# A change to a kernel

A Trainium2 kernel in raw Bass. Each change is traced through the code before it is run; then its result is given, and at the end why.

## The inputs

The reference program's inputs, by name, type and shape:

~~~text
x: float32 [8, 256, 256]
ctx_1024: float32 [8, 77, 256]
mask_Bx1xSxS2_ff1: float32 [8, 1, 256, 77]
g_xattn: float32 [1]
g_ffn: float32 [1]
L0_xattn_wq_w: float32 [256, 256]
L0_xattn_wq_b: float32 [256]
L0_xattn_wk_w: float32 [256, 256]
L0_xattn_wk_b: float32 [256]
L0_xattn_wv_w: float32 [256, 256]
L0_xattn_wv_b: float32 [256]
L0_xattn_wo_w: float32 [256, 256]
L0_xattn_wo_b: float32 [256]
L0_ffn_router_w: float32 [256, 4]
L0_ffn_router_b: float32 [4]
L0_ffn_w1: float32 [4, 256, 1024]
L0_ffn_w3: float32 [4, 256, 1024]
L0_ffn_w2: float32 [4, 1024, 256]
~~~

## The kernel

This version passes the check below. Parts that the changes do not touch are left out, as marked.

~~~python
from contextlib import ExitStack
import numpy as np
import concourse.bass as bass
from concourse import mybir
from concourse.alu_op_type import AluOpType as ALU
ACT = mybir.ActivationFunctionType
F32 = mybir.dt.float32
F32R = mybir.dt.float32r
AX = mybir.AxisListType
P = 128
B, SQ, D = 8, 256, 256
SK = 77
H, DH = 16, 16
E, F = 4, 1024
T = B * SQ
NT = T // P
QT = SQ // P
DC = D // P
HG = H // DC
GK = HG * SK
BK = 4 * SK
# ... lines 22 to 29 stand in the diff
NTC = T // TC
MASKED = -1e9 * 4.0
EPS = 1e-5
def constants():
# ... lines 34 to 45 stand in the diff
        def sb(name, shape, dt=F32, stack=keep):
            return stack.enter_context(nc.sbuf_tensor(name, shape, dt))
        def sem(name):
            return keep.enter_context(nc.semaphore(name))
        xall = sb("xall", [P, NT, D])
        logits = sb("logits", [P, NT, E])
        gates = sb("gates", [P, NT, E])
        xt_hi = sb("xt_hi", [P, DC, T], F32R)
        xt_lo = sb("xt_lo", [P, DC, T], F32R)
        wa_hi = sb("wa_hi", [P, 3, 2048], F32R)
        wa_lo = sb("wa_lo", [P, 3, 2048], F32R)
        stage = sb("stage", [P, 2048])
        tanh_g = sb("tanh_g", [P, 2])
        gate_in = sb("gate_in", [P, 2])
        rbias = sb("rbias", [P, E])
        tie = sb("tie", [P, E, E])
        att = ExitStack()
        maskt = sb("maskt", [P, NT, SK], stack=att)
# ... lines 64 to 70 stand in the diff
        wos = sb("wos", [P, DC, D], stack=att)
        rws = sb("rws", [P, DC, E], stack=att)
        bqs = sb("bqs", [P, DC], stack=att)
        bks = sb("bks", [P, DC], stack=att)
        bvs = sb("bvs", [P, D], stack=att)
# ... lines 76 to 82 stand in the diff
        mv1 = sb("mv1", [P, NT, 2], stack=att)
        vareps1 = sb("vareps1", [P, NT], stack=att)
        rstd1 = sb("rstd1", [P, NT], stack=att)
        stats = sb("stats", [P, QT, 6], stack=att)
        mv = sb("mv", [P, QT, 2], stack=att)
        vareps = sb("vareps", [P, QT], stack=att)
        rstd = sb("rstd", [P, QT], stack=att)
        xn = sb("xn", [P, QT, D], stack=att)
        xn2 = sb("xn2", [P, QT, D], stack=att)
        xnT = sb("xnT", [P, DC, SQ], stack=att)
# ... lines 93 to 109 stand in the diff
        ld_rest = sem("ld_rest")
        cleared = sem("cleared")
        ctx_turned, ctx_copied = sem("ctx_turned"), sem("ctx_copied")
        keys_done, keys_copied = sem("keys_done"), sem("keys_copied")
        vals_done, vals_copied = sem("vals_done"), sem("vals_copied")
        bo_ready = sem("bo_ready")
        tanh_done = sem("tanh_done")
        stat_step, aggr_step, stat_done, rstd_done, norm_done = sem("stat_step"), sem("aggr_step"), sem("stat_done"), sem("rstd_done"), sem("norm_done")
        stat2_step, aggr2_step, stat2_done, rstd2_done, norm2_done = sem("stat2_step"), sem("aggr2_step"), sem("stat2_done"), sem("rstd2_done"), sem("norm2_done")
        xT_done, xT_copied = sem("xT_done"), sem("xT_copied")
# ... lines 120 to 125 stand in the diff
        av_done, rden_done, av_copied = sem("av_done"), sem("rden_done"), sem("av_copied")
        wo_done, x2_done = sem("wo_done"), sem("x2_done")
        x2T_done, x2T_copied = sem("x2T_done"), sem("x2T_copied")
        xhi_done, xlo_done = sem("xhi_done"), sem("xlo_done")
        lg_done, lg_copied = sem("lg_done"), sem("lg_copied")
        staged, w_hi_done, w_lo_done = sem("staged"), sem("w_hi_done"), sem("w_lo_done")
        out_written = sem("out_written")
        def wide(ap, n):
            return ap.unsqueeze(1).to_broadcast([ap.shape[0], n, ap.shape[1]])
        with nc.Block() as block:
            @block.sync
            def _(sp):
                for dst, src in ((xall[:, 0:QT, :], x[0:1].rearrange("b (t p) d -> p (b t) d", p=P)),
                                 (ident[:], ident_in)):
# ... lines 140 to 144 left out
                for dst, src in ((maskt[:], mask.rearrange("b o (t p) k -> p (b o t) k", p=P)),
                                 (xall[:, QT:, :], x[1:].rearrange("b (t p) d -> p (b t) d", p=P)),
                                 (wqs[:], wq.rearrange("(c p) n -> p c n", p=P)),
                                 (wos[:], wo.rearrange("(c p) n -> p c n", p=P)),
                                 (rws[:], rw.rearrange("(c p) n -> p c n", p=P))):
# ... lines 150 to 156 left out
            def _(act):
                act.dma_start(owner[:], owner_in.rearrange("p (c n) -> p c n", c=NC)).then_inc(ld_ctx, 16)
                act.dma_start(spread[:], spread_in).then_inc(ld_ctx, 16)
                act.dma_start(head_rows[:], head_rows_in).then_inc(ld_ctx, 16)
# ... lines 161 to 163 left out
                for dst, src in ((bvs[:], bv), (bos[:], bo), (rbias[:], rb), (gate_in[:, 0:1], g_xattn), (gate_in[:, 1:2], g_ffn)):
                    act.dma_start(dst, src.unsqueeze(0).to_broadcast([P, src.shape[0]])).then_inc(ld_ctx, 16)
                act.dma_start(tie[:], tie_in.rearrange("p (i j) -> p i j", i=E)).then_inc(ld_ctx, 16)
                act.wait_ge(ld_ctx, LD_CTX)
                act.activation(tanh_g[:], gate_in[:], ACT.Tanh).then_inc(tanh_done, 1)
                for g in range(DC):
                    act.wait_ge(keys_done, g + 1)
                    act.activation(kT[:, g, :].rearrange("p (h n) -> p h n", h=2), ps_scores[g][:, :, 0:4 * SK],
                                   ACT.Identity, bias=bks[:, g:g + 1]).then_inc(keys_copied, 1)
                def xT_copy(b):
                    act.wait_ge(xT_done, b + 1)
                    act.copy(xnT[:].rearrange("p c n -> p (c n)"), ps_misc[:]).then_inc(xT_copied, 1)
                def q_copy(b):
                    act.wait_ge(q_done, b + 1)
                    act.activation(qT[:, 0, :], ps_misc[:, 0:SQ], ACT.Identity, bias=bqs[:, 0:1]).then_inc(q_copied, 1)
                    act.activation(qT[:, 1, :], ps_misc[:, SQ:], ACT.Identity, bias=bqs[:, 1:2]).then_inc(q_copied, 1)
                def exponent(b, s, first):
                    act.wait_ge(shifted, NS * b + s + 1)
                    if not (first and s < 2):
                        act.wait_ge(turned, NS * b + s - 1)
# ... lines 184 to 219 stand in the diff
                body(1)
                for m in range(3):
                    act.wait_ge(staged, 16 * (m + 1))
                    act.copy(wa_hi[:, m], stage[:]).then_inc(w_hi_done, 1)
# ... lines 224 to 240 stand in the diff
                    if not (isinstance(b, int) and b == 0):
                        pool.wait_ge(scores_done, NS * (b - 1) + QT * (g + 1))
                    pool.tensor_tensor(kblock[:, g], wide(kT[:, g, bass.ds(b * SK, SK)], HG),
                                       head_rows[:].unsqueeze(2).to_broadcast([P, HG, SK]), ALU.mult).then_inc(kblock_done, 1)
                def bias_add(b):
                    pool.wait_ge(norm_done, 2 * b + 2)
# ... lines 247 to 254 stand in the diff
                        keys(b + 1, 1)
                pool.wait_ge(cleared, 1)
                rsqrt(0, 0, QT)
                pool.wait_ge(keys_copied, 2)
                keys(0, 0)
                keys(0, 1)
                pool.wait_ge(tanh_done, 1)
                pool.tensor_scalar(bos[:], bos[:], tanh_g[:, 0:1], 0.0, ALU.mult, ALU.add).then_inc(bo_ready, 1)
                pool.wait_ge(bo_ready, 1)
                bias_add(0)
                rsqrt(1, QT, NT)
                body(0, first=True)
                body(1)
                for m in range(3):
                    pool.wait_ge(w_hi_done, m + 1)
# ... lines 270 to 277 stand in the diff
                    dve.wait_ge(ld_first, 16 * 2)
                    dve.wait_ge(signal, value)
                def stats_of_x(t0, t1):
                    for t in range(t0, t1):
                        dve.bn_stats(stats1[:, t], xall[:, t]).then_inc(stat_step, 1)
                    dve.wait_ge(stat_step, t1)
                    for t in range(t0, t1):
                        dve.bn_aggr(mv1[:, t], stats1[:, t]).then_inc(aggr_step, 1)
                    dve.wait_ge(aggr_step, t1)
                    dve.tensor_scalar(vareps1[:, t0:t1], mv1[:, t0:t1, 1], EPS, None, ALU.add).then_inc(stat_done, 1)
                def norm(b):
                    if isinstance(b, int) and b < 2:
                        dve.wait_ge(rstd_done, b + 1)
                    if not (isinstance(b, int) and b == 0):
                        dve.wait_ge(xT_done, b)
                    for t in range(QT):
                        dve.tensor_scalar(xn[:, t], xall[:, bass.ds(b * QT + t, 1), :].rearrange("p o d -> p (o d)"),
                                          mv1[:, bass.ds(b * QT + t, 1), 0], rstd1[:, bass.ds(b * QT + t, 1)], ALU.subtract, ALU.mult).then_inc(norm_done, 1)
                def residual(b):
                    dve.wait_ge(wo_done, b + 1)
                    dve.wait_ge(biased, b + 1)
                    dve.scalar_tensor_tensor(out=xall[:, bass.ds(b * QT, QT), :], in0=ps_misc[:].rearrange("p (t d) -> p t d", t=QT),
                                             scalar=tanh_g[:, 0:1], in1=xall[:, bass.ds(b * QT, QT), :],
                                             op0=ALU.mult, op1=ALU.add).then_inc(x2_done, 1)
                def stat2(b):
                    wait_apart(x2_done, b + 1)
                    for t in range(QT):
                        st = dve.bn_stats(stats[:, t], xall[:, bass.ds(b * QT + t, 1), :].rearrange("p o d -> p (o d)"))
                    st.then_inc(stat2_step, 1)
                    wait_apart(stat2_step, b + 1)
                    for t in range(QT):
                        st = dve.bn_aggr(mv[:, t], stats[:, t])
                    st.then_inc(aggr2_step, 1)
                    dve.wait_ge(aggr2_step, b + 1)
                    if not (isinstance(b, int) and b == 0):
                        dve.wait_ge(rstd2_done, b)
                    dve.tensor_scalar(vareps[:], mv[:, :, 1], EPS, None, ALU.add).then_inc(stat2_done, 1)
                def norm2(b):
                    dve.wait_ge(rstd2_done, b + 1)
                    if not (isinstance(b, int) and b == 0):
                        dve.wait_ge(x2T_done, b)
                    for t in range(QT):
                        dve.tensor_scalar(xn2[:, t], xall[:, bass.ds(b * QT + t, 1), :].rearrange("p o d -> p (o d)"),
                                          mv[:, t, 0:1], rstd[:, t:t + 1], ALU.subtract, ALU.mult).then_inc(norm2_done, 1)
                def softmax(b, s, first):
                    n = NS * b + s
                    t = s % QT
                    sc = score[:, s % 2]
# ... lines 326 to 336 stand in the diff
                    dve.wait_ge(soft_step, 3 * n + 2)
# ... lines 338 to 386 stand in the diff
                    dve.wait_ge(ctx_turned, c + 1)
                    dve.tensor_copy(ctxT[:, c, :].rearrange("p (h n) -> p h n", h=2), ps_scores[c][:, :, 0:4 * SK]).then_inc(ctx_copied, 1)
# ... lines 389 to 398 stand in the diff
                body(0, first=True)
# ... lines 400 to 419 stand in the diff
                    mm.then_inc(xT_done, 1)
# ... lines 421 to 439 stand in the diff
                    g, t = s // QT, s % QT
                    if s == 0:
                        pe.wait_ge(q_copied, 2 * b + 2)
# ... lines 443 to 449 stand in the diff
                    mm.then_inc(scores_done, 1)
                def turn_p(b, s, first):
                    pe.wait_ge(exp_done, NS * b + s + 1)
                    if not (first and s == 0):
                        pe.wait_ge(turned_copied, 2 * (NS * b + s))
                    for c in range(NC):
# ... lines 456 to 520 stand in the diff
                    for b in range(B):
                        mm = pe.transpose(ps_scores[c][:, b // 4, (b % 4) * SK:(b % 4 + 1) * SK], ctxs[:, b, c * P:(c + 1) * P], ident[0:SK, 0:SK])
                    mm.then_inc(ctx_turned, 1)
                pe.wait_ge(ctx_copied, 2)
                for g in range(DC):
                    for h in range(2):
                        for c in range(DC):
                            mm = pe.matmul(ps_scores[g][:, h, 0:4 * SK], wks[:, c, g * P:(g + 1) * P], ctxT[:, c, h * 4 * SK:(h + 1) * 4 * SK],
                                           start=(c == 0), stop=(c == DC - 1))
                    mm.then_inc(keys_done, 1)
                turn_x(0, True)
                for i in range(2):
                    pe.wait_ge(keys_copied, i + 1)
                    for j in range(4):
                        for c in range(DC):
                            mm = pe.matmul(ps_scores[i][0:SK, j // 2, (j % 2) * D:(j % 2 + 1) * D], ctxT[:, c, (4 * i + j) * SK:(4 * i + j + 1) * SK],
                                           wvs[:, c, :], start=(c == 0), stop=(c == DC - 1))
# ... lines 538 to 551 stand in the diff
        wb_lo = sb("wb_lo", [P, 3, 2048], F32R, stack=ffn)
        act_g = sb("act_g", [P, TC], stack=ffn)
        hid = sb("hid", [P, TC], stack=ffn)
        hid_hi = sb("hid_hi", [P, 2, TC], F32R, stack=ffn)
        hid_lo = sb("hid_lo", [P, 2, TC], F32R, stack=ffn)
        rt_a = sb("rt_a", [P, NT, E, E], stack=ffn)
        rt_b = sb("rt_b", [P, NT, E, E], stack=ffn)
        rt_p = sb("rt_p", [P, NT, E], stack=ffn)
        rt_s = sb("rt_s", [P, NT], stack=ffn)
        ps_g = ffn.enter_context(nc.psum_tensor("ps_g", [P, 2, TC], F32))
        ps_u = ffn.enter_context(nc.psum_tensor("ps_u", [P, 2, TC], F32))
        ps_y = ffn.enter_context(nc.psum_tensor("ps_y", [P, 1, 4, D], F32))
        rt_step, rt_exp = sem("rt_step"), sem("rt_exp")
        up_done, silu_done, hid_done, hid_hi_done, hid_lo_done = sem("up_done"), sem("silu_done"), sem("hid_done"), sem("hid_hi_done"), sem("hid_lo_done")
        y_step, y_added = sem("y_step"), sem("y_added")
# ... lines 567 to 569 left out
        with nc.Block() as block:
            @block.sync
            def _(sp):
                for e in range(1, E):
# ... lines 574 to 578 left out
                for j in range(NTC):
                    sp.wait_ge(y_added, TPC * ((E - 1) * NTC + j + 1))
# ... lines 581 to 583 left out
            def _(act):
                def split(e):
                    for m in range(3):
# ... lines 587 to 590 left out
                        act.copy(sets[e % 2][m][0], stage[:]).then_inc(w_hi_done, 1)
# ... lines 592 to 594 left out
                for e in range(E):
                    with act.Fori(0, NTC) as j:
                        for f in range(FC):
# ... lines 598 to 606 left out
                            act.copy(hid_hi[:, f % 2], hid[:]).then_inc(hid_hi_done, 1)
                    if e + 2 < E:
                        split(e + 2)
            @block.vector
            def _(dve):
# ... lines 612 to 621 left out
                def over(ap):
                    return ap.unsqueeze(2).to_broadcast([P, NT, E])
                link(dve.tensor_reduce(rt_s[:], logits[:], AX.X, ALU.max))
                link(dve.tensor_tensor(rt_p[:], logits[:], over(rt_s[:]), ALU.subtract))
                dve.wait_ge(rt_exp, 1)
                link(dve.tensor_reduce(rt_s[:], rt_p[:], AX.X, ALU.add))
                link(dve.reciprocal(rt_s[:], rt_s[:]))
                link(dve.tensor_tensor(rt_p[:], rt_p[:], over(rt_s[:]), ALU.mult))
                other = rt_p[:].unsqueeze(2).to_broadcast([P, NT, E, E])
                own = rt_p[:].unsqueeze(3).to_broadcast([P, NT, E, E])
                link(dve.tensor_tensor(rt_a[:], other, own, ALU.is_equal))
                link(dve.tensor_tensor(rt_a[:], rt_a[:], tie[:].unsqueeze(1).to_broadcast([P, NT, E, E]), ALU.mult))
                link(dve.tensor_tensor(rt_b[:], other, own, ALU.is_gt))
                link(dve.tensor_tensor(rt_a[:], rt_a[:], rt_b[:], ALU.add))
                link(dve.tensor_reduce(gates[:], rt_a[:], AX.X, ALU.add))
                link(dve.tensor_scalar(gates[:], gates[:], 2.0, None, ALU.is_lt))
                link(dve.tensor_tensor(gates[:], gates[:], rt_p[:], ALU.mult))
                link(dve.tensor_reduce(rt_s[:], gates[:], AX.X, ALU.add))
                link(dve.reciprocal(rt_s[:], rt_s[:]))
                link(dve.tensor_scalar(rt_s[:], rt_s[:], tanh_g[:, 1:2], None, ALU.mult))
                link(dve.tensor_tensor(gates[:], gates[:], over(rt_s[:]), ALU.mult))
                split(1)
                for e in range(E):
                    with dve.Fori(0, NTC) as j:
                        for f in range(FC):
# ... lines 647 to 649 left out
                            dve.tensor_tensor(hid[:], act_g[:], ps_u[:, f % 2], ALU.mult).then_inc(hid_done, 1)
# ... lines 651 to 655 left out
                        for t in range(TPC):
                            tok = xall[:, bass.ds(j * TPC + t, 1), :].rearrange("p o d -> p (o d)")
                            dve.scalar_tensor_tensor(out=tok, in0=ps_y[:, 0, t], scalar=gates[:, bass.ds(j * TPC + t, 1), e:e + 1].rearrange("p o d -> p (o d)"),
                                                     in1=tok, op0=ALU.mult, op1=ALU.add).then_inc(y_added, 1)
                    if e + 2 < E:
                        split(e + 2)
            @block.tensor
            def _(pe):
                def down(e, j, f):
# ... lines 665 to 669 left out
                    for t in range(TPC):
                        hh, hl = (h[:, f % 2, t * P:(t + 1) * P] for h in (hid_hi, hid_lo))
                        for i, (a, w) in enumerate(((hh, w2h), (hh, w2l), (hl, w2h))):
                            mm = pe.matmul(ps_y[:, 0, t], a, w[:, f, :], start=(f == 0 and i == 0 and t % 2 == 0),
                                           stop=(f == FC - 1 and i == 2), skip_group_check=True)
                    mm.then_inc(y_step, 1)
                for e in range(E):
                    pe.wait_ge(w_lo_done, 3 * (e + 1))
                    with pe.Fori(0, NTC) as j:
                        for f in range(FC + 1):
                            if f < FC:
                                n = e * NTC * FC + j * FC + f
                                pe.wait_ge(hid_done, n - 1 if f >= 2 else e * NTC * FC + j * FC)
                                for m, dst in ((0, ps_g), (1, ps_u)):
                                    wh, wl = (s.rearrange("p (c n) -> p c n", c=DC)[:, :, f * P:(f + 1) * P] for s in sets[e % 2][m])
                                    k = 0
                                    for c in range(DC):
                                        xh, xl = (xx[:, c, bass.ds(j * TC, TC)] for xx in (xt_hi, xt_lo))
                                        for a, r in ((wh, xh), (wh, xl), (wl, xh)):
                                            mm = pe.matmul(dst[:, f % 2], a[:, c], r, start=(k == 0), stop=(k == 5))
                                            k += 1
                                mm.then_inc(up_done, 1)
# ... lines 692 to 695 left out
_CONST = ["ident", "head_rows", "owner", "spread", "tie"]
# ... lines 697 to 699 left out
def kernel(**inputs):
# ... lines 701 to 704 left out
    for name, a in [(n, inputs[n]) for n in _INS] + list(constants().items()):
        a = np.ascontiguousarray(a)
        arrays[f"in_{name}"] = a
        args.append(nc.dram_tensor(f"in_{name}", a.shape, mybir.dt.from_np(a.dtype), kind="ExternalInput").ap())
    result = nc.dram_tensor("out_x", (B, SQ, D), F32, kind="ExternalOutput").ap()
# ... lines 710 to 712 left out
~~~

## The check

Each version is built for the chip and then run in the instruction-level simulator with its race detector on. The run must end, and the outputs must be finite and agree with the reference within bounds. A version can fail by a data race, a semaphore race, a deadlock, NaN or inf, wrong values, a read of memory that it has not written, or a refusal by the build. The simulator fills memory that was never written with NaN and refuses most reads of bytes that still belong to an earlier tile.

## Change 1, to the kernel above

~~~diff
--- before.py
+++ after.py
@@ -22,8 +22,9 @@
 NC = -(-GK // P)
 ROWS = [min(P, GK - c * P) for c in range(NC)]
 HEAD0 = [c * P // SK for c in range(NC)]
-WIDTH = [((c * P + ROWS[c] - 1) // SK - HEAD0[c] + 1) * DH for c in range(NC)]
-VW = 48
+VH = DH + 1
+WIDTH = [((c * P + ROWS[c] - 1) // SK - HEAD0[c] + 1) * VH for c in range(NC)]
+VC = max(WIDTH)
 NS = 2 * QT
 FC = F // P
 TC = 512
@@ -34,12 +35,14 @@
     row = np.arange(NC * P)
     ident = np.eye(P, dtype=np.float32)
     head_rows = (np.arange(P)[:, None] // DH == np.arange(HG)[None]).astype(np.float32)
-    owner = (row[:, None] // SK == np.arange(P)[None] // DH).astype(np.float32)
-    owner = owner.reshape(NC, P, P).transpose(1, 0, 2).reshape(P, NC * P)
+    owner = np.zeros((P, NC, VC), np.float32)
+    for c in range(NC):
+        rows, cols = c * P + np.arange(ROWS[c])[:, None], HEAD0[c] * VH + np.arange(WIDTH[c])[None]
+        owner[:ROWS[c], c, :WIDTH[c]] = rows // SK == cols // VH
     spread = (row[None] % SK == np.arange(SK)[:, None]).astype(np.float32)
     tie = (np.arange(E)[None, :] < np.arange(E)[:, None]).astype(np.float32).reshape(1, E * E)
     tie = np.repeat(tie, P, 0)
-    return {"ident": ident, "head_rows": head_rows, "owner": np.ascontiguousarray(owner), "spread": spread, "tie": tie}
+    return {"ident": ident, "head_rows": head_rows, "owner": owner.reshape(P, NC * VC), "spread": spread, "tie": tie}
 def flamingo_block(nc, x, ctx_in, mask, g_xattn, g_ffn, wq, bq, wk, bk, wv, bv, wo, bo,
                    rw, rb, w1, w3, w2, ident_in, head_rows_in, owner_in, spread_in, tie_in, out):
     with ExitStack() as keep:
@@ -64,7 +67,7 @@
         ctxs = sb("ctxs", [SK, B, D], stack=att)
         ctxT = sb("ctxT", [P, DC, B * SK], stack=att)
         kT = sb("kT", [P, DC, B * SK], stack=att)
-        vals = sb("vals", [SK, B, D], stack=att)
+        vals = sb("vals", [SK, B, H * VH], stack=att)
         wqs = sb("wqs", [P, DC, D], stack=att)
         wks = sb("wks", [P, DC, D], stack=att)
         wvs = sb("wvs", [P, DC, D], stack=att)
@@ -76,7 +79,7 @@
         bos = sb("bos", [P, D], stack=att)
         ident = sb("ident", [P, P], stack=att)
         head_rows = sb("head_rows", [P, HG], stack=att)
-        owner = sb("owner", [P, NC, P], stack=att)
+        owner = sb("owner", [P, NC, VC], stack=att)
         spread = sb("spread", [SK, NC * P], stack=att)
         half = sb("half", [P, NT], stack=att)
         stats1 = sb("stats1", [P, NT, 6], stack=att)
@@ -93,17 +96,18 @@
         xn2T = sb("xn2T", [P, DC, SQ], stack=att)
         qT = sb("qT", [P, DC, SQ], stack=att)
         kblock = sb("kblock", [P, DC, HG, SK], stack=att)
-        vblock = sb("vblock", [P, NC, DC, P], stack=att)
+        vblock = sb("vblock", [P, NC, B, DC, VC], stack=att)
         score = sb("score", [P, 2, HG, SK], stack=att)
         zero_at = sb("zero_at", [P, HG, SK], stack=att)
         top = sb("top", [P, HG], stack=att)
         prob = sb("prob", [P, 2, HG * SK], stack=att)
-        probT = sb("probT", [P, DC, NC, SQ], stack=att)
-        rden = sb("rden", [P, SQ], stack=att)
-        ctxn = sb("ctxn", [P, DC, SQ], stack=att)
+        probT = sb("probT", [P, 2, NC, P], stack=att)
+        rden = sb("rden", [P, HG], stack=att)
+        ctxn = sb("ctxn", [P, QT, H, DH], stack=att)
+        ctxnT = sb("ctxnT", [P, DC, SQ], stack=att)
         ps_scores = [att.enter_context(nc.psum_tensor(f"ps_scores{i}", [P, 2, 512], F32)) for i in range(2)]
         ps_probT = att.enter_context(nc.psum_tensor("ps_probT", [P, 2, 512], F32))
-        ps_av = att.enter_context(nc.psum_tensor("ps_av", [P, 2, SQ], F32))
+        ps_av = att.enter_context(nc.psum_tensor("ps_av", [P, HG, VH], F32))
         ps_misc = att.enter_context(nc.psum_tensor("ps_misc", [P, 512], F32))
         ld_first = sem("ld_first")
         ld_ctx = sem("ld_ctx")
@@ -120,6 +124,7 @@
         q_done, q_copied = sem("q_done"), sem("q_copied")
         kblock_done = sem("kblock_done")
         vspread_done, vblock_done = sem("vspread_done"), sem("vblock_done")
+        ctxT_done, ctxT_copied = sem("ctxT_done"), sem("ctxT_copied")
         biased = sem("biased")
         scores_done, masked, soft_step, shifted = sem("scores_done"), sem("masked"), sem("soft_step"), sem("shifted")
         exp_done, turned, turned_copied = sem("exp_done"), sem("turned"), sem("turned_copied")
@@ -184,36 +189,31 @@
                     act.activation(prob[:, s % 2, :], score[:, s % 2].rearrange("p h k -> p (h k)"), ACT.Exp,
                                    scale=0.25).then_inc(exp_done, 1)
                 def probT_copy(b, s, first):
-                    g, t = s // QT, s % QT
-                    act.wait_ge(turned, NS * b + s + 1)
-                    if not first:
-                        act.wait_ge(av_done, 2 * b + g - 1)
-                    act.copy(probT[:, g, 0:4, t * P:(t + 1) * P],
-                             ps_probT[:, 0, :].rearrange("p (c n) -> p c n", c=4)).then_inc(turned_copied, 1)
-                    act.copy(probT[0:ROWS[4], g, 4, t * P:(t + 1) * P], ps_probT[0:ROWS[4], 1, 0:P]).then_inc(turned_copied, 1)
-                def x2T_copy(b, first):
-                    act.wait_ge(x2T_done, b + 1)
-                    if not first:
-                        act.wait_ge(xlo_done, b)
-                        act.wait_ge(lg_done, b)
-                    act.copy(xn2T[:].rearrange("p c n -> p (c n)"), ps_misc[:]).then_inc(x2T_copied, 1)
-                    act.wait_ge(x2T_copied, b + 1)
-                    act.copy(xt_hi[:, :, bass.ds(b * SQ, SQ)], xn2T[:]).then_inc(xhi_done, 1)
+                    n = NS * b + s
+                    act.wait_ge(turned, n + 1)
+                    if not (first and s < 2):
+                        act.wait_ge(av_done, n - 1)
+                    act.copy(probT[:, s % 2, 0:4], ps_probT[:, 0, :].rearrange("p (c n) -> p c n", c=4)).then_inc(turned_copied, 1)
+                    act.copy(probT[0:ROWS[4], s % 2, 4], ps_probT[0:ROWS[4], 1, 0:P]).then_inc(turned_copied, 1)
+                def ctxT_copy(b):
+                    act.wait_ge(ctxT_done, b + 1)
+                    act.copy(ctxnT[:].rearrange("p c n -> p (c n)"), ps_misc[:]).then_inc(ctxT_copied, 1)
                 def body(b, first=False, last=False):
+                    if not first:
+                        exponent(b - 1, 3, False)
+                        probT_copy(b - 1, 3, False)
                     exponent(b, 0, first)
-                    if not first:
-                        x2T_copy(b - 1, isinstance(b, int) and b == 1)
-                    exponent(b, 1, first)
-                    probT_copy(b, 0, first)
-                    exponent(b, 2, first)
                     if not last:
                         xT_copy(b + 1)
-                    probT_copy(b, 1, first)
-                    exponent(b, 3, first)
+                    probT_copy(b, 0, first)
+                    if not first:
+                        ctxT_copy(b - 1)
+                    exponent(b, 1, first)
                     if not last:
                         q_copy(b + 1)
+                    probT_copy(b, 1, first)
+                    exponent(b, 2, first)
                     probT_copy(b, 2, first)
-                    probT_copy(b, 3, first)
                 xT_copy(0)
                 q_copy(0)
                 body(0, first=True)
@@ -224,17 +224,27 @@
                 with act.Fori(2, B - 1) as b:
                     body(b)
                 body(B - 1, last=True)
-                x2T_copy(B - 1, False)
+                exponent(B - 1, 3, False)
+                probT_copy(B - 1, 3, False)
+                ctxT_copy(B - 1)
+                for b in range(B):
+                    act.wait_ge(x2T_done, b + 1)
+                    if b:
+                        act.wait_ge(xlo_done, b)
+                        act.wait_ge(lg_done, b)
+                    act.copy(xn2T[:].rearrange("p c n -> p (c n)"), ps_scores[b % 2][:, 0]).then_inc(x2T_copied, 1)
+                    act.wait_ge(x2T_copied, b + 1)
+                    act.copy(xt_hi[:, :, b * SQ:(b + 1) * SQ], xn2T[:]).then_inc(xhi_done, 1)
             @block.gpsimd
             def _(pool):
                 pool.memset(half[:], -0.5).then_inc(cleared, 1)
-                pool.memset(vblock[:], 0.0).then_inc(cleared, 1)
+                pool.memset(vals[:], 1.0).then_inc(cleared, 1)
                 def rsqrt(i, t0, t1):
                     pool.wait_ge(stat_done, i + 1)
                     pool.tensor_tensor(rstd1[:, t0:t1], vareps1[:, t0:t1], half[:, t0:t1], ALU.pow).then_inc(rstd_done, 1)
                 def rsqrt2(b):
                     pool.wait_ge(stat2_done, b + 1)
-                    if not (isinstance(b, int) and b == 0):
+                    if b:
                         pool.wait_ge(norm2_done, 2 * b)
                     pool.tensor_tensor(rstd[:], vareps[:], half[:, 0:QT], ALU.pow).then_inc(rstd2_done, 1)
                 def keys(b, g):
@@ -247,8 +257,6 @@
                     pool.tensor_tensor(xall[:, bass.ds(b * QT, QT), :], xall[:, bass.ds(b * QT, QT), :], wide(bos[:], QT),
                                        ALU.add).then_inc(biased, 1)
                 def body(b, first=False, last=False):
-                    if not first:
-                        rsqrt2(b - 1)
                     if not last:
                         keys(b + 1, 0)
                         bias_add(b + 1)
@@ -270,8 +278,8 @@
                     pool.tensor_tensor(wa_lo[:, m], stage[:], wa_hi[:, m].bitcast(F32), ALU.subtract).then_inc(w_lo_done, 1)
                 with pool.Fori(2, B - 1) as b:
                     body(b)
-                body(B - 1, last=True)
-                rsqrt2(B - 1)
+                for b in range(B):
+                    rsqrt2(b)
             @block.vector
             def _(dve):
                 def wait_apart(signal, value):
@@ -326,11 +334,10 @@
                     dve.wait_ge(scores_done, n + 1)
                     if not (first and s < 2):
                         dve.wait_ge(exp_done, n - 1)
-                    mk = maskt[:, bass.ds(b * QT + t, 1), :].to_broadcast([P, 4, SK])
-                    for h in range(2):
-                        dve.tensor_tensor(sc[:, 4 * h:4 * h + 4], ps_scores[s % 2][:, h, 0:BK].rearrange("p (h k) -> p h k", h=4), mk,
-                                          ALU.mult).then_inc(masked, 1)
-                    dve.wait_ge(masked, 2 * n + 2)
+                    mk = maskt[:, bass.ds(b * QT + t, 1), :].unsqueeze(2).to_broadcast([P, 2, 4, SK])
+                    dve.tensor_tensor(sc.rearrange("p (a h) k -> p a h k", a=2), ps_scores[s % 2][:, :, 0:BK].rearrange("p a (h k) -> p a h k", h=4),
+                                      mk, ALU.mult).then_inc(masked, 1)
+                    dve.wait_ge(masked, n + 1)
                     dve.tensor_scalar(zero_at[:], sc, 0.0, MASKED, ALU.is_equal, ALU.mult).then_inc(soft_step, 1)
                     dve.wait_ge(soft_step, 3 * n + 1)
                     dve.tensor_tensor(sc, sc, zero_at[:], ALU.add).then_inc(soft_step, 1)
@@ -338,49 +345,48 @@
                     dve.tensor_reduce(top[:], sc, AX.X, ALU.max).then_inc(soft_step, 1)
                     dve.wait_ge(soft_step, 3 * n + 3)
                     dve.tensor_tensor(sc, sc, top[:].unsqueeze(2).to_broadcast([P, HG, SK]), ALU.subtract).then_inc(shifted, 1)
-                def context(b, g, first):
-                    dve.wait_ge(av_done, 2 * b + g + 1)
-                    if not (first and g == 0):
-                        dve.wait_ge(av_copied, 2 * b + g)
-                    dve.reciprocal(rden[:], ps_av[:, 1, :]).then_inc(rden_done, 1)
-                    dve.wait_ge(rden_done, 2 * b + g + 1)
-                    if not first:
-                        dve.wait_ge(wo_done, b)
-                    dve.tensor_tensor(ctxn[:, g, :], ps_av[:, 0, :], rden[:], ALU.mult).then_inc(av_copied, 1)
-                def values(b):
-                    dve.wait_ge(vspread_done, b + 1)
-                    for c in range(NC):
-                        cols = slice(HEAD0[c] * DH, HEAD0[c] * DH + WIDTH[c])
-                        dve.tensor_tensor(vblock[0:ROWS[c], c, :, cols],
-                                          ps_misc[0:ROWS[c], c * 2 * VW:(c + 1) * 2 * VW].rearrange("p (g n) -> p g n", g=DC)[:, :, 0:WIDTH[c]],
-                                          wide(owner[0:ROWS[c], c, cols], DC), ALU.mult).then_inc(vblock_done, 1)
+                def context(b, s, first):
+                    n = NS * b + s
+                    g, t = s // QT, s % QT
+                    dve.wait_ge(av_done, n + 1)
+                    if not (first and s == 0):
+                        dve.wait_ge(av_copied, n)
+                    dve.reciprocal(rden[:], ps_av[:, :, DH]).then_inc(rden_done, 1)
+                    dve.wait_ge(rden_done, n + 1)
+                    if not first:
+                        dve.wait_ge(ctxT_done, b)
+                    dve.tensor_tensor(ctxn[:, t, g * HG:(g + 1) * HG, :], ps_av[:, :, 0:DH],
+                                      rden[:].unsqueeze(2).to_broadcast([P, HG, DH]), ALU.mult).then_inc(av_copied, 1)
+                def values(c, i):
+                    dve.wait_ge(vspread_done, 2 * c + i + 1)
+                    n = WIDTH[c]
+                    half_b = slice(i * B // 2, (i + 1) * B // 2)
+                    dve.tensor_tensor(vblock[0:ROWS[c], c, half_b, :, 0:n].rearrange("p b g n -> p (b g) n"),
+                                      ps_scores[c % 2][0:ROWS[c], i, 0:B * n].rearrange("p (a n) -> p a n", n=n),
+                                      wide(owner[0:ROWS[c], c, 0:n], B), ALU.mult).then_inc(vblock_done, 1)
                 def split2(b):
                     dve.wait_ge(xhi_done, b + 1)
-                    dve.tensor_tensor(xt_lo[:, :, bass.ds(b * SQ, SQ)], xn2T[:], xt_hi[:, :, bass.ds(b * SQ, SQ)].bitcast(F32),
+                    dve.tensor_tensor(xt_lo[:, :, b * SQ:(b + 1) * SQ], xn2T[:], xt_hi[:, :, b * SQ:(b + 1) * SQ].bitcast(F32),
                                       ALU.subtract).then_inc(xlo_done, 1)
                 def logit(b):
                     dve.wait_ge(lg_done, b + 1)
-                    dve.tensor_tensor(logits[:, bass.ds(b * QT, QT), :], ps_misc[:, 0:QT * E].rearrange("p (t e) -> p t e", t=QT),
+                    dve.tensor_tensor(logits[:, bass.ds(b * QT, QT), :], ps_scores[b % 2][:, 1, 0:QT * E].rearrange("p (t e) -> p t e", t=QT),
                                       wide(rbias[:], QT), ALU.add).then_inc(lg_copied, 1)
                 def body(b, first=False, last=False):
+                    if not first:
+                        context(b - 1, 2, False)
                     softmax(b, 0, first)
-                    if not first:
-                        residual(b - 1)
-                        stat2(b - 1)
-                    softmax(b, 1, first)
-                    if not first:
-                        norm2(b - 1)
                     if not last:
                         norm(b + 1)
+                    if not first:
+                        context(b - 1, 3, False)
+                    softmax(b, 1, first)
+                    context(b, 0, first)
                     softmax(b, 2, first)
-                    if not first:
-                        split2(b - 1)
-                        logit(b - 1)
+                    context(b, 1, first)
+                    if not first:
+                        residual(b - 1)
                     softmax(b, 3, first)
-                    context(b, 0, first)
-                    context(b, 1, first)
-                    if not last:
-                        values(b + 1)
                 dve.wait_ge(ld_first, 16 * 2)
                 stats_of_x(0, QT)
                 for c in range(DC):
@@ -389,10 +395,15 @@
                 norm(0)
                 for i in range(2):
                     dve.wait_ge(vals_done, i + 1)
-                    dve.tensor_tensor(vals[:, 4 * i:4 * i + 4, :], ps_scores[i][0:SK].rearrange("p h (b n) -> p (h b) n", b=2),
-                                      wide(bvs[0:SK, :], 4), ALU.add).then_inc(vals_copied, 1)
-                dve.wait_ge(cleared, 2)
-                values(0)
+                    if i == 0:
+                        dve.wait_ge(cleared, 2)
+                    for j in range(4):
+                        dve.tensor_tensor(vals[:, 4 * i + j, :].rearrange("p (h n) -> p h n", n=VH)[:, :, 0:DH],
+                                          ps_scores[i][0:SK, j // 2, (j % 2) * D:(j % 2 + 1) * D].rearrange("p (h n) -> p h n", n=DH),
+                                          bvs[0:SK, :].rearrange("p (h n) -> p h n", n=DH), ALU.add).then_inc(vals_copied, 1)
+                for c in range(NC):
+                    for i in range(2):
+                        values(c, i)
                 dve.wait_ge(tanh_done, 1)
                 dve.wait_ge(ld_rest, 16 * 5)
                 stats_of_x(QT, NT)
@@ -400,20 +411,25 @@
                 with dve.Fori(1, B - 1) as b:
                     body(b)
                 body(B - 1, last=True)
+                context(B - 1, 2, False)
+                context(B - 1, 3, False)
                 residual(B - 1)
-                stat2(B - 1)
-                norm2(B - 1)
+                for b in range(B):
+                    stat2(b)
+                    norm2(b)
+                    if b:
+                        split2(b - 1)
+                        logit(b - 1)
                 split2(B - 1)
                 logit(B - 1)
             @block.tensor
             def _(pe):
                 def turn_x(b, first):
                     pe.wait_ge(norm_done, 2 * b + 2)
-                    if not first:
-                        pe.wait_ge(x2T_copied, b - 1)
-                    else:
-                        if b == 1:
-                            pe.wait_ge(vblock_done, NC)
+                    if not (isinstance(b, int) and b == 0):
+                        pe.wait_ge(q_copied, 2 * b)
+                    if not first:
+                        pe.wait_ge(x2_done, b - 1)
                     for c in range(DC):
                         for t in range(QT):
                             mm = pe.transpose(ps_misc[:, c * SQ + t * P:c * SQ + (t + 1) * P], xn[:, t, c * P:(c + 1) * P], ident[:])
@@ -421,19 +437,20 @@
                 def project_q(b, first):
                     pe.wait_ge(xT_copied, b + 1)
                     if not first:
-                        pe.wait_ge(lg_copied, b - 1)
+                        pe.wait_ge(ctxT_copied, b - 1)
                     for g in range(DC):
                         for c in range(DC):
                             mm = pe.matmul(ps_misc[:, g * SQ:(g + 1) * SQ], wqs[:, c, g * P:(g + 1) * P], xnT[:, c, :],
                                            start=(c == 0), stop=(c == DC - 1))
                     mm.then_inc(q_done, 1)
-                def spread_v(b):
-                    pe.wait_ge(q_copied, 2 * b + 2)
-                    for c in range(NC):
-                        c0 = HEAD0[c] * DH
-                        mm = pe.matmul(ps_misc[0:ROWS[c], c * 2 * VW:(c + 1) * 2 * VW].rearrange("p (g n) -> p g n", g=DC)[:, :, 0:WIDTH[c]],
+                def spread_v(c, i):
+                    if c >= 2:
+                        pe.wait_ge(vblock_done, 2 * (c - 2) + i + 1)
+                    for j in range(B // 2):
+                        n = WIDTH[c]
+                        mm = pe.matmul(ps_scores[c % 2][0:ROWS[c], i, j * 2 * n:(j + 1) * 2 * n].rearrange("p (g n) -> p g n", g=DC),
                                        spread[:, c * P:c * P + ROWS[c]],
-                                       vals[:, bass.ds(b, 1), :].rearrange("p o (g n) -> p (o g) n", g=DC)[:, :, c0:c0 + WIDTH[c]],
+                                       vals[:, i * B // 2 + j, :].rearrange("p (g n) -> p g n", g=DC)[:, :, HEAD0[c] * VH:HEAD0[c] * VH + n],
                                        start=True, stop=True)
                     mm.then_inc(vspread_done, 1)
                 def scores(b, s, first):
@@ -443,7 +460,7 @@
                     if t == 0:
                         pe.wait_ge(kblock_done, 2 * b + g + 1)
                     if not (first and s < 2):
-                        pe.wait_ge(masked, 2 * (NS * b + s - 1))
+                        pe.wait_ge(masked, NS * b + s - 1)
                     for h in range(2):
                         mm = pe.matmul(ps_scores[s % 2][:, h, 0:BK], qT[:, g, t * P:(t + 1) * P],
                                        kblock[:, g, 4 * h:4 * h + 4].rearrange("p h k -> p (h k)"), start=True, stop=True)
@@ -456,65 +473,60 @@
                         o = ps_probT[0:ROWS[c], c // 4, (c % 4) * P:(c % 4 + 1) * P]
                         mm = pe.transpose(o, prob[:, s % 2, c * P:c * P + ROWS[c]], ident[:])
                     mm.then_inc(turned, 1)
-                def attend(b, g, first):
-                    pe.wait_ge(turned_copied, 2 * (NS * b + QT * (g + 1)))
-                    if not (first and g == 0):
-                        pe.wait_ge(av_copied, 2 * b + g)
-                    if g == 0:
-                        pe.wait_ge(vblock_done, NC * (b + 1))
+                def attend(b, s, first):
+                    n, g = NS * b + s, s // QT
+                    pe.wait_ge(turned_copied, 2 * (n + 1))
+                    if not (first and s == 0):
+                        pe.wait_ge(av_copied, n)
                     for c in range(NC):
-                        pe.matmul(ps_av[:, 0, :], vblock[0:ROWS[c], c, g, :], probT[0:ROWS[c], g, c, :], start=(c == 0), stop=(c == NC - 1))
-                    for c in range(NC):
-                        mm = pe.matmul(ps_av[:, 1, :], owner[0:ROWS[c], c, :], probT[0:ROWS[c], g, c, :], start=(c == 0), stop=(c == NC - 1))
+                        w = WIDTH[c]
+                        mm = pe.matmul(ps_av[:].rearrange("p h n -> p (h n)")[:, HEAD0[c] * VH:HEAD0[c] * VH + w], probT[0:ROWS[c], s % 2, c, :],
+                                       vblock[0:ROWS[c], c, bass.ds(b, 1), g, 0:w].rearrange("p o n -> p (o n)"),
+                                       start=(c == 0), stop=(c == NC - 1), skip_group_check=True)
                     mm.then_inc(av_done, 1)
+                def turn_ctx(b, last):
+                    pe.wait_ge(av_copied, NS * (b + 1))
+                    if last:
+                        pe.wait_ge(x2_done, b)
+                    else:
+                        pe.wait_ge(xT_copied, b + 3)
+                    for g in range(DC):
+                        for t in range(QT):
+                            mm = pe.transpose(ps_misc[:, g * SQ + t * P:g * SQ + (t + 1) * P],
+                                              ctxn[:, t, g * HG:(g + 1) * HG, :].rearrange("p h n -> p (h n)"), ident[:])
+                    mm.then_inc(ctxT_done, 1)
                 def project_o(b, last):
-                    pe.wait_ge(av_copied, 2 * b + 2)
-                    if last:
-                        pe.wait_ge(lg_copied, b)
-                    else:
-                        pe.wait_ge(vblock_done, NC * (b + 2))
+                    pe.wait_ge(ctxT_copied, b + 1)
+                    if not last:
+                        pe.wait_ge(q_copied, 2 * (b + 3))
                     for t in range(QT):
                         for g in range(DC):
-                            mm = pe.matmul(ps_misc[:, t * D:(t + 1) * D], ctxn[:, g, t * P:(t + 1) * P], wos[:, g, :],
+                            mm = pe.matmul(ps_misc[:, t * D:(t + 1) * D], ctxnT[:, g, t * P:(t + 1) * P], wos[:, g, :],
                                            start=(g == 0), stop=(g == DC - 1))
                     mm.then_inc(wo_done, 1)
-                def turn_x2(b):
-                    pe.wait_ge(norm2_done, 2 * b + 2)
-                    for c in range(DC):
-                        for t in range(QT):
-                            mm = pe.transpose(ps_misc[:, c * SQ + t * P:c * SQ + (t + 1) * P], xn2[:, t, c * P:(c + 1) * P], ident[:])
-                    mm.then_inc(x2T_done, 1)
-                def route(b, last):
-                    pe.wait_ge(x2T_copied, b + 1)
-                    if not last:
-                        pe.wait_ge(xT_copied, b + 3)
-                    for t in range(QT):
-                        for c in range(DC):
-                            mm = pe.matmul(ps_misc[:, t * E:(t + 1) * E], xn2T[:, c, t * P:(t + 1) * P], rws[:, c, :],
-                                           start=(c == 0), stop=(c == DC - 1))
-                    mm.then_inc(lg_done, 1)
                 def body(b, first=False, last=False):
-                    scores(b, 0, first)
                     scores(b, 1, first)
                     if not first:
-                        turn_x2(b - 1)
-                    turn_p(b, 0, first)
+                        turn_p(b - 1, 3, False)
+                        attend(b - 1, 3, False)
                     scores(b, 2, first)
                     if not last:
                         turn_x(b + 1, first)
-                    turn_p(b, 1, first)
-                    if not first:
-                        route(b - 1, last)
+                    turn_p(b, 0, first)
+                    if not first:
+                        turn_ctx(b - 1, last)
+                    attend(b, 0, first)
                     scores(b, 3, first)
-                    attend(b, 0, first)
                     if not last:
                         project_q(b + 1, first)
-                    turn_p(b, 2, first)
-                    turn_p(b, 3, first)
+                    turn_p(b, 1, first)
+                    if not first:
+                        project_o(b - 1, last)
                     attend(b, 1, first)
                     if not last:
-                        spread_v(b + 1)
-                    project_o(b, last)
+                        scores(b + 1, 0, False)
+                    turn_p(b, 2, first)
+                    attend(b, 2, first)
                 pe.wait_ge(ld_first, 16 * 2)
                 pe.wait_ge(ld_ctx, LD_CTX)
                 for c in range(DC):
@@ -538,14 +550,33 @@
                     mm.then_inc(vals_done, 1)
                 pe.wait_ge(ld_rest, 16 * 5)
                 project_q(0, True)
-                pe.wait_ge(vals_copied, 2)
-                spread_v(0)
+                pe.wait_ge(vals_copied, B)
+                for c in range(NC):
+                    for i in range(2):
+                        spread_v(c, i)
+                pe.wait_ge(vblock_done, 2 * NC)
+                scores(0, 0, True)
                 body(0, first=True)
                 with pe.Fori(1, B - 1) as b:
                     body(b)
                 body(B - 1, last=True)
-                turn_x2(B - 1)
-                route(B - 1, True)
+                turn_p(B - 1, 3, False)
+                attend(B - 1, 3, False)
+                turn_ctx(B - 1, True)
+                project_o(B - 1, True)
+                for b in range(B):
+                    if True:
+                        pe.wait_ge(norm2_done, 2 * b + 2)
+                        for c in range(DC):
+                            for t in range(QT):
+                                mm = pe.transpose(ps_scores[b % 2][:, 0, c * SQ + t * P:c * SQ + (t + 1) * P], xn2[:, t, c * P:(c + 1) * P], ident[:])
+                        mm.then_inc(x2T_done, 1)
+                        pe.wait_ge(x2T_copied, b + 1)
+                        for t in range(QT):
+                            for c in range(DC):
+                                mm = pe.matmul(ps_scores[b % 2][:, 1, t * E:(t + 1) * E], xn2T[:, c, t * P:(t + 1) * P], rws[:, c, :],
+                                               start=(c == 0), stop=(c == DC - 1))
+                        mm.then_inc(lg_done, 1)
         att.close()
         ffn = ExitStack()
         wb_hi = sb("wb_hi", [P, 3, 2048], F32R, stack=ffn)
~~~

### Trace

1. Hunks in order.
- Constants: `VH = 17`, `WIDTH` in units of `VH`, `VC = max(WIDTH)`; `owner` becomes [P, NC, VC].
- Buffers: `vals` [SK, B, 272], `vblock` [P, NC, B, DC, VC], `probT` [P, 2, NC, P], `rden` [P, HG], `ctxn` [P, QT, H, DH], new `ctxnT`; `ps_av` [P, 8, 17].
- New semaphores `ctxT_done`, `ctxT_copied`.
- ScalarE: `probT_copy` by slot `s % 2`, new `ctxT_copy` from `ps_misc`, reordered body, tail loop copying `xn2T` from `ps_scores[b % 2][:, 0]`.
- GpSimd: memset of `vals` to 1.0 replaces that of `vblock`; `rsqrt2` moves to a tail loop.
- VectorE: one `masked` increment per step, `context` per step, `values(c, i)` before the loop, `logit` from `ps_scores`, tail loop.
- TensorE: new waits in `turn_x`, `project_q`; `spread_v(c, i)` into `ps_scores`; `attend` per step; new `turn_ctx`; reordered body; tail loop.

2. Numbers. DC = 2, HG = 8, GK = 616, NC = 5, ROWS = [128, 128, 128, 128, 104], HEAD0 = [0, 1, 3, 4, 6]. Last heads are 127//77 = 1, 255//77 = 3, 383//77 = 4, 511//77 = 6, 615//77 = 7. WIDTH = [34, 51, 34, 51, 34], VC = 51, NS = 4.

3. Space. `vblock` goes from 5·2·128·4 = 5120 to 5·8·2·51·4 = 16320 bytes (+11200). `probT` goes from 10240 to 5120 (−5120). `vals` +512, `owner` 2560 to 1020 (−1540), `rden` 1024 to 32 (−992), `ctxn` stays 2048, `ctxnT` +2048. Net +6108 bytes. Persistent buffers: `xall` 16384, `xt_*` 32768, `wa_*` 49152, `stage` 8192, about 107 KB. The attention buffers add roughly 85 KB, about 192 KB against about 208 KiB (212992 bytes), so the margin is near 20 KB. PSUM: 2 + 2 + 2 + 1 + 1 = 8 banks, with `ps_av` at 544 bytes.

4. Is `vals` fully written? The memset writes 1.0 everywhere and makes `cleared` 2; VectorE waits `cleared, 2` before overwriting columns `0:DH` of each head. Eight adds give `vals_copied` = 8, which `pe.wait_ge(vals_copied, B)` expects. That wait also frees both `ps_scores` tensors of the value projections before `spread_v` writes them.

5. `spread_v(c, i)` writes bank `i` of `ps_scores[c % 2]`, 4·2·51 = 408 columns at most, under 512. `values(c, i)` waits `vspread_done` ≥ 2c+i+1 and reads `0:B*n`, the same columns. Reuse at c = 2, i = 0 waits `vblock_done` ≥ 1, the read of (0, 0); at c = 4, i = 1 it waits 6, the read of (2, 1). In `vblock`, the b step is 102 and the g step 51 with count 2, so `(b g)` merges. `scores(0, 0)` follows `pe.wait_ge(vblock_done, 2 * NC)`. `attend` reads only `0:ROWS[c]`, `0:w`, all written.

6. Accumulation in `attend`. Column ranges are 0:34, 17:68, 51:85, 68:119, 102:136, with `start` only at c = 0. The Trainium skill, "PSUM — Partial Sum Buffer", states that the first flag clears the written-bits of the whole bank on the quadrants written, and that later matmuls add where set and overwrite where clear. All 128 partitions are written, so overlapped heads add and new heads overwrite. Column `DH` of each head sums the probabilities through the ones column. The values follow.

7. The users of `ps_misc` in TensorE's `body(b)`, in program order: `turn_x(b + 1)`, `turn_ctx(b - 1)`, `project_q(b + 1)`, `project_o(b - 1)`. Increments of `xT_done` come only from `turn_x`: `turn_x(0)` in the prologue gives 1, `body(0)` gives 2 through `turn_x(1)`, `body(1)` gives 3 through `turn_x(2)`. `xT_copy(k)` waits `xT_done` ≥ k+1 and makes `xT_copied` k+1.

8. Can `turn_ctx` meet its wait? In `body(1)` the call is `turn_ctx(0, False)` with `pe.wait_ge(xT_copied, b + 3)`, that is 3. The value 3 comes from `xT_copy(2)`, in ScalarE's `body(1)`, and needs `turn_x(2)`, issued earlier in the same body. That count is attainable. `project_o(0)` waits `q_copied` ≥ 6; `q_copy(0)`, `(1)`, `(2)` give 2, 4, 6, and `project_q(2)` precedes it. Attainable too. `turn_x(2)` waits `x2_done` ≥ 1 by `b - 1` with b = 2.

9. Who raises `x2_done` to 1? Only `residual(0)`, which stands in VectorE's `body(1)` and begins with `dve.wait_ge(wo_done, b + 1)`, value 1. `wo_done` is raised only by `project_o`. Is there a `project_o(0)` before `turn_x(2)`? TensorE's `body(0, first=True)` skips `project_o` under `if not first`. The prologue printed in the diff holds `project_q(0, True)`, the `spread_v` calls and `scores(0, 0, True)`, no `project_o`. The first is `project_o(b - 1, last)` in `body(1)`, eight calls after `turn_x(b + 1, first)`.

10. The cycle with numbers. In the loop trip b = 1, `first` is False, so `turn_x(2, False)` executes `pe.wait_ge(x2_done, b - 1)` with its own b = 2: `x2_done` ≥ 1. TensorE stops there with `wo_done` = 0. VectorE cannot pass `wait_ge(wo_done, 1)`; it stops even earlier, at `softmax(1, 1)` or `context(1, 0)`, whose `dve.wait_ge(av_done, 5)` needs `attend(1, 0)`, also behind `turn_x(2)`. `x2_done` stays 0 on every schedule. The earlier writer by `project_o` that `turn_x(b + 1)` follows is `project_o(b - 2)` in the previous body, read by `residual(b - 2)`, which gives `x2_done` = b−1 in body terms; the wait asks for b, one more than exists.

11. Does anything fail before that point? In `body(0)`: `turn_x(1)` waits `q_copied` ≥ 2 and `norm_done` ≥ 4; `norm(1)` waits `xT_done` ≥ 1. `xT_copy(1)` overwrites `xnT`, read by `project_q(0)`; it waits `xT_done` ≥ 2, raised by transposes that sit behind `q_copied` ≥ 2 and so behind `q_done` ≥ 1. `q_copy(1)` overwrites `qT`, read by `scores(0, 3)`; it waits `q_done` ≥ 2 from `project_q(1)`, issued after `scores(0, 3)`, and the Trainium skill, "TensorE: Matmul & The Clock Gate", states that matmuls start and end in program order. `scores(0, 2)` waits `masked` ≥ 1, the read of step 0; `scores(1, 0)` waits 3, the read of step 2. `probT_copy` at n = 2 waits `av_done` ≥ 1, the reader of slot 0. `attend` at n waits `av_copied` ≥ n. ScalarE's `q_copy(1)` follows `exponent(0, 1)`, which needs only `scores(0, 1)`. No cycle or unordered pair appears there.

12. Operands. The mask operand `maskt[:, ds(.., 1), :]` is [P, 1, SK]; `unsqueeze(2)` gives [P, 1, 1, SK], broadcast to [P, 2, 4, SK], three free dims and one PSUM input. `attend` uses a loop-dependent index on the moving operand only. Whether a matmul output of 51 columns at an odd fp32 offset is restricted, the Trainium skill does not say beyond speed.

13. Tail loops, briefly. The transposes into `ps_scores[b % 2][:, 0]` for b+2 follow `pe.wait_ge(x2T_copied, b + 1)`. The router matmul into bank 1 for b+2 has no wait on `lg_copied`; it follows `norm2(b + 2)` through `norm2_done`, which VectorE issues after `logit(b)`. That code lies after the stall.

14. Weighing. The cycle `turn_x(2)` → `x2_done` → `residual(0)` → `wo_done` → `project_o(0)` → behind `turn_x(2)` is certain and is met in the second batch. The tail lies later; a refusal of a new operand has no support in the printed lines. The forecast is a deadlock in TensorE's trip b = 1.

Verdict before the run: it deadlocks (chance of passing: 2 in 100).

### Result

The version deadlocked.

~~~text
DeadlockException: Deadlock detected!
simulate(): machine quiescent with 18 timeline(s) still parked — deadlock:
  Core 0: PE waits for DVE, DVE waits for PE.
  The program has branches, so an instruction said to be still to come may never run.
  Core 0: PE is stuck at I-1233 (Matmult, kernel.py:435): x2_done (Sem143) is 0 and must be >= 1. DVE I-711 (TensorScalarPtr, kernel.py:307) wo
~~~

## Trying a fix

Steps 9 and 10 found it: `x2_done` is 0 and must be >= 1 at kernel.py:435 on PE. The wait in `turn_x` needs `b - 2`, the count of the last earlier `project_o`. The DVE sentence is cut. The other `ps_misc` waits count correctly.

~~~diff
--- before.py
+++ after.py
@@ -430,5 +430,5 @@
                         pe.wait_ge(q_copied, 2 * b)
                     if not first:
-                        pe.wait_ge(x2_done, b - 1)
+                        pe.wait_ge(x2_done, b - 2)
                     for c in range(DC):
                         for t in range(QT):
~~~

`turn_x(2)` now asks for 0, and `turn_x(b)` asks for `residual(b - 3)`, which finished the last `ps_misc` contents by `project_o`. The remaining waits of the steady body resolve in program order. The risk lies in code never reached so far: the looped operands and the tail, where `route` writing bank 1 relies on `norm2_done` coming after `logit`. VectorE issues `logit(b)` before `norm2(b + 2)`, so the order should hold. Chance of passing: 83 in 100.

The patched version passed the check.

The run confirms the patch: the deadlock is gone and the tail passed as it stands; the patched version was not run on a chip. The patch cures the fault and gives up nothing. In the forecast, "`route` writing bank 1" names a function that the change removed; the tail's router matmul is meant. "never reached so far: the looped operands" is false: `attend(b - 1, 3, False)` stands before `turn_x` in the loop body.

## Why change 1 failed

The rule comes from the code: a wait must not ask for a count whose only producer depends on later work of the waiting engine.

Before the change, `turn_x` waited on `x2T_copied` with `b - 1`. `turn_x2(b - 1)`, whose result feeds that count, stood earlier in the same body, and `project_o(b, last)` closed each body. The change moved `project_o` one body later.

A chip would hang too (not run), since a semaphore wait that can never be met hangs the kernel.

The trace in hindsight. Steps 9 and 10 decided it; step 10's count matches the repair.

False:
- Step 3, "roughly 85 KB", "margin is near 20 KB": attention buffers total 99964 bytes, with 107104 persistent 207068, a margin of about 5,700 against about 212,800. The build accepted it.
- Step 9, "eight calls after": seven.
- Step 10, "at `softmax(1, 1)` or": its waits, `scores_done` ≥ 6 and `exp_done` ≥ 4, are met; VectorE stops in `context(1, 0)`.
- Step 11, "needs only `scores(0, 1)`": it waits `shifted` ≥ 2, from `softmax(0, 1)`, behind `norm(1)`.
- Step 12, "does not say beyond speed": the start rule is stated. An fp32 PSUM operand may start at any multiple of its element size, which is 4 bytes, so an odd fp32 offset is allowed, and a matmul output may have up to 512 columns within one bank.

The build took step 12's operands. Step 13's tail lines stand unchanged in the patched version, where no race was reported; on a chip, not run.

To carry over. When a change moves a pipeline stage into the next loop trip, recompute every wait that counts on its results: run the first trip in which the wait is active and check that no link in the chain of producers for that count is work that the waiting engine issues only after the wait.
